# A change to a kernel

A Trainium2 kernel in raw Bass. Each change is traced through the code before it is run; then its result is given, and at the end why.

## The inputs

From the reference program:

~~~python
kernel_name = 'mk_decoder_preln_d1_seqx_r4_e17f54'
~~~

The reference program's inputs, by name, type and shape:

~~~text
x: float32 [4, 512, 512]
ctx_2048: float32 [4, 512, 512]
L0_attn_wq: float32 [512, 2048]
L0_attn_wk: float32 [512, 512]
L0_attn_wv: float32 [512, 512]
L0_attn_wo: float32 [2048, 512]
L0_ffn_Wg: float32 [512, 8]
L0_ffn_W1: float32 [8, 512, 704]
L0_ffn_W3: float32 [8, 512, 704]
L0_ffn_W2: float32 [8, 704, 512]
L0_ffn_sw1: float32 [512, 704]
L0_ffn_sw3: float32 [512, 704]
L0_ffn_sw2: float32 [704, 512]
~~~

## The kernel

This version passes the check below. Parts that the changes do not touch are left out, as marked.

~~~python
import numpy as np
import concourse.bass as bass
from concourse import mybir
from contextlib import ExitStack
NT, D, NB, TB = 16, 512, 4, 4
NG, HG, DH = 8, 4, 64
NE, CAP, HID = 8, 256, 704
EPS = 1e-5
BIG = 1e30
NU = NG * NB
NH = 4 * NU
NP, UP, NR = 17, 11, 6
NEP = NU // 2
# ... lines 14 to 19 stand in the diff
    def wait_ge(self, sem, value):
        if self.seen.get(id(sem), 0) < value:
            self.engine.wait_ge(sem, value)
            self.seen[id(sem)] = value
def slots():
    side = {}
    def plan(s, stage, b, i=0):
        side.setdefault(s, []).append((stage, b, i))
    first = ("route_turn", "cross_turn", "logits", "choose", "place", "cross_product")
    for b in range(NB):
        s = 16 * (b - 1)
        for i in range(TB):
            plan(s - 13 + i if b else s - 3 + i // 2, "stats2", b, i)
            plan(s + 1 + i, "cross_turn", b, i)
            plan(s + 2 + i, "cross_product", b, i)
            plan(s - 1 + i, "cross_round", b, i)
            plan(s + 7 + i // 2, "norm3", b, i)
            plan(s + 9 + i // 2, "route_turn", b, i)
        plan(s - (7 if b else 2), "norm2", b)
# ... lines 39 to 53 left out
def maxima():
    return [8 * (m // 3) + 3 + m % 3 for m in range(NCTX)]
def background():
    return [61 + 4 * j for j in range(NCTX)]
def decoder(nc, x_in, ctx_in, wqkv_in, wo_in, wg_in, wf_in, ident_in, mask_in, rope_in, ksin_in, rank_in, tri_in, out):
    F32, F32R, BF16 = mybir.dt.float32, mybir.dt.float32r, mybir.dt.bfloat16
    I32, U32 = mybir.dt.int32, mybir.dt.uint32
    ALU, ACT, AX = mybir.AluOpType, mybir.ActivationFunctionType, mybir.AxisListType
    with ExitStack() as root:
        scope = [root]
        def sem(name):
            return root.enter_context(nc.semaphore(name))
        def sb(name, shape, dt=F32):
            return scope[-1].enter_context(nc.sbuf_tensor(name, shape, dt))
        bank = [root.enter_context(nc.psum_tensor(f"bank{i}", [128, 512], F32)) for i in range(8)]
        X = sb("X", [128, NT, D])
        XT = [sb(f"XT{b}", [128, 2, 4, 512], F32R) for b in range(2)]
        ident = sb("ident", [128, 128])
# ... lines 72 to 75 left out
        wam = sb("wam", [128, NCTX, 4])
        wsc = sb("wsc", [128, 2, 4 * NCTX])
# ... lines 78 to 88 left out
        ql = sb("ql", [128, 2, 512], F32R)
# ... lines 90 to 134 left out
        Graw = sb("Graw", [128, 4, 8])
        rank = sb("rank", [128, 8])
        tri = sb("tri", [128, 128])
        trib = sb("trib", [128, 128], BF16)
        oneb = sb("oneb", [128, 128], BF16)
        lg = sb("lg", [128, 32])
        le = sb("le", [128, NT * 8])
        lq = sb("lq", [128, 32])
        lp = sb("lp", [128, 32])
        ohb = sb("ohb", [128, 32], BF16)
        cum = sb("cum", [128, 5, 8], BF16)
        sm = sb("sm", [128, 4, 4])
        kp = sb("kp", [128, NT])
        gk = sb("gk", [128, NT])
        gs = sb("gs", [128, NT])
        sidx = sb("sidx", [128, NT], U32)
        gidx = sb("gidx", [128, NT], U32)
        XE = XN[:, :, :].rearrange("p (z i) d -> p z i d", z=2)
# ... lines 153 to 158 stand in the diff
        d_ident, d_tab, d_wq, d_wo, d_kr, d_kt, d_k, d_zero, d_scat, d_out = (
            sem(f"d_{n}") for n in ("ident", "tab", "wq", "wo", "kr", "kt", "k", "zero", "scat", "out"))
        d_q = [sem(f"d_q{i}") for i in range(4)]
        d_ring = [sem(f"d_ring{i}") for i in range(NR)]
        d_cw = [sem(f"d_cw{i}") for i in range(3)]
        d_by = [sem(f"d_by{i}") for i in range(2)]
        d_keep = sem("d_keep")
        d_saved = sem("d_saved")
        d_again = [sem(f"d_again{i}") for i in range(3)]
        d_xe = [sem(f"d_xe{i}") for i in range(2)]
        d_oe = [sem(f"d_oe{i}") for i in range(2)]
        d_g = [sem(f"d_g{i}") for i in range(len(G))]
        p_xt, p_q, p_kv, p_vt, p_s, p_pt, p_pv, p_ao = (
            sem(f"p_{n}") for n in ("xt", "q", "kv", "vt", "s", "pt", "pv", "ao"))
        p_turn, p_prod, p_logits, p_lt, p_place, p_up, p_down = (
            sem(f"p_{n}") for n in ("turn", "prod", "logits", "lt", "place", "up", "down"))
        a_xt, a_wq, a_wo, a_kv, a_kh, a_vh, a_qh, a_exp, a_tmp, a_pt, a_o = (
            sem(f"a_{n}") for n in ("xt", "wq", "wo", "kv", "kh", "vh", "qh", "exp", "tmp", "pt", "o"))
        a_scaled, a_kept = sem("a_scaled"), sem("a_kept")
        a_turn, a_lg, a_const, a_piece, a_silu, a_h, a_oe, a_gate = (
            sem(f"a_{n}") for n in ("turn", "lg", "const", "piece", "silu", "h", "oe", "gate"))
# ... lines 180 to 190 stand in the diff
        turns = [x for x in in_order if x[0] in ("context_turn", "cross_turn", "route_turn", "expert_turn")]
        turns += [("expert_turn", m, i) for m in range(1, NE) for i in range(2)]
        turn_at = {x: n for n, x in enumerate(turns)}
        NCT = 4
        rounds = [x for x in in_order if x[0] == "cross_round"]
        begins = {at: j for j, at in enumerate(background())}
        takes = {at: m for m, at in enumerate(maxima())}
        round_at = {x: n for n, x in enumerate(rounds)}
        six = [x for x in in_order if x[0] in ("cross_product", "logits", "choose", "place")]
        six_at = {x: n for n, x in enumerate(six)}
        off = [0, 128, 384, 768]
        NX = 2 * NB
        def set_of(x):
            return 0 if x < 2 * NB - 1 else x - 6
        def bank_of(u, part):
            return bank[6 + (3 * u + part) % 2]
        def wait_part(need, u, part):
            if u < 0:
# ... lines 209 to 253 left out
        def wait_attention(need):
            need.wait_ge(p_ao, NH)
            need.wait_ge(a_o, NH // 2)
            need.wait_ge(v_x, NH)
            need.wait_ge(g_o, NH // 2)
        def wait_piece(need, m, p):
            need.wait_ge(a_piece, NP * m + p + 1)
            if p % 2:
                need.wait_ge(g_piece, 8 * m + p // 2 + 1)
# ... lines 263 to 273 left out
        def wait_wq(need, ep, part):
# ... lines 275 to 278 left out
            if part == 1:
                need.wait_ge(v_wq, ep + 1)
            else:
                need.wait_ge(g_wq, 2 * ep + part // 2 + 1)
        def wait_wo(need, ep, half):
            need.wait_ge(a_wo, 2 * ep + half + 1)
            if half == 0:
                need.wait_ge(g_wo, ep + 1)
            else:
                need.wait_ge(v_wo, ep + 1)
        def wait_wraw(need, ep):
            for part in range(3):
                wait_wq(need, ep, part)
        def wait_q(need, u):
            need.wait_ge(d_q[u % 4], 256 * (u // 4 + 1))
        def wait_xt(need, t):
            need.wait_ge(a_xt, t)
            need.wait_ge(v_xt, t)
        def wait_bank5(need, h, user):
# ... lines 298 to 312 stand in the diff
            stage, b, i = x
            if stage == "context_turn":
                if b == 0:
                    need.wait_ge(p_kv, NU - 1)
                else:
                    need.wait_ge(p_prod, 4 * b)
            elif stage == "cross_turn":
                if b == 0:
                    need.wait_ge(p_kv, NU)
                elif b == 1:
                    wait_attention(need)
                else:
                    need.wait_ge(p_down, 4 * (b - 1))
            elif stage == "route_turn":
                need.wait_ge(p_prod, b * TB + i + 1)
            elif b == 0:
                need.wait_ge(p_down, 2 * 6)
            elif b == 1:
                need.wait_ge(p_logits, NB)
# ... lines 332 to 334 left out
        def tensor_engine(e):
            need = Once(e)
            def turn_tile(src, ps):
                need.wait_ge(d_ident, 16)
                for c in range(4):
                    last = e.transpose(ps[:, tokens(c)], src[:, tokens(c)], ident[:, :])
                return last
            def first_turn(t, k):
                need.wait_ge(v_xn, t + 1)
                turn_tile(xn[xn_of(t)], bank[k]).then_inc(p_xt, 1)
# ... lines 345 to 348 left out
            def scores(h, qb):
                u, j = divmod(h, 4)
                n = 4 * h + 3 - qb
                ps = bank[n % 2]
                k = max(256, (qb + 1) * 128)
                lhs = QT[:, u % 2, j, tokens(qb)]
                wait_q(need, u)
                need.wait_ge(a_kh, u + 1)
                need.wait_ge(g_kl, u + 1)
                need.wait_ge(d_kt, 16 * (u + 1))
                if n < 2:
                    wait_xt(need, 2 * TB)
                else:
                    need.wait_ge(v_mask, n - 1)
                e.matmul(ps[:, 0:k], lhs, KT[:, u % 2, 0, 0:k], start=True, stop=False)
                e.matmul(ps[:, 0:k], lhs, KT[:, u % 2, 1, 0:k], start=False, stop=True).then_inc(p_s, 1)
            def turn_v(u):
                need.wait_ge(a_kv, u + 1)
                if u >= 2:
# ... lines 368 to 380 stand in the diff
                else:
                    wait_xt(need, 2 * TB)
                for m, (kb, qb) in enumerate(PT_BLOCKS[part]):
                    src = P[:, h % 3, off[qb] + kb * 128:off[qb] + (kb + 1) * 128]
                    last = e.transpose(ps[:, tokens(m)], src, ident[:, :])
                last.then_inc(p_pt, 1)
            def weigh(h):
                u, j = divmod(h, 4)
                ps = bank[5]
                need.wait_ge(a_pt, 3 * h + 3)
                need.wait_ge(v_pt, 3 * h + 3)
                need.wait_ge(a_vh, u + 1)
                need.wait_ge(v_vl, u + 1)
                need.wait_ge(g_pad, 2)
                wait_bank5(need, h + 3, "weigh")
                for kb in range(4):
                    lhs = VS[:, u % 3, kb, :, :].rearrange("p a d -> p (a d)")
                    q = min(kb * 128, 256)
# ... lines 399 to 413 left out
            def attn_out(n):
# ... lines 415 to 417 left out
                ps = bank[7 if late else 5][:, :]
                wait_wo(need, ep, 0)
                need.wait_ge(a_o, 2 * u + 2)
                need.wait_ge(g_o, 2 * u + 2)
# ... lines 422 to 425 left out
                else:
                    need.wait_ge(v_x, n)
# ... lines 428 to 448 left out
            def turn(x):
# ... lines 450 to 464 left out
                elif stage == "cross_turn":
                    need.wait_ge(g_q, round_at["cross_round", b, i] + 1)
# ... lines 467 to 470 left out
                turn_tile(turned_from(x), bank[turn_bank(n)]).then_inc(p_turn, 1)
            def cross_product(b, i):
# ... lines 473 to 477 left out
                for c in range(4):
                    last = three(bank[6][:, :], yh[:, c, tokens(i)], yl[:, c, tokens(i)], CTh[:, c, :], CTl[:, c, :],
                                 c == 0, c == 3)
                last.then_inc(p_prod, 1)
            def logits(b):
# ... lines 483 to 486 left out
                need.wait_ge(g_const, 5)
                wait_bank6(("logits", b, 0))
                for c in range(4):
                    last = three(bank[6][:, :], Gh[:, c, :], Gl[:, c, :], YTh[b % 2][:, c, :], YTl[b % 2][:, c, :],
                                 c == 0, c == 3)
                last.then_inc(p_logits, 1)
            def choose(b):
                need.wait_ge(a_lg, b + 1)
                wait_bank6(("choose", b, 0))
                turn_tile(LG, bank[6]).then_inc(p_lt, 1)
            def place(b):
                need.wait_ge(v_cum, b + 1)
                need.wait_ge(a_const, 2)
                need.wait_ge(g_const, 4)
                wait_bank6(("place", b, 0))
                e.matmul(bank[6][:, 0:32], trib[:, :], ohb[:, :], start=True, stop=False)
                e.matmul(bank[6][:, 0:32], oneb[:, :], cum[:, 0:4, :].rearrange("p i e -> p (i e)"), start=False,
# ... lines 504 to 517 left out
            def ffn(x, k):
# ... lines 519 to 526 left out
                if k < 6:
                    ps = bank[CHUNK_BANK[k % 3]]
# ... lines 529 to 544 left out
                for i in range(2):
                    ps, sl = bank[2 + i][:, :], tokens(i)
# ... lines 547 to 560 left out
            for t in range(TB):
                first_turn(t, t)
            for h in range(-8, NH + 7):
# ... lines 564 to 566 left out
                    scores(h, 3)
                    scores(h, 2)
                if unit < NU:
                    for at in range(3 * k, 3 * k + 2):
                        project(unit, at // 4, at % 4)
                if 0 <= h - 3 < NH:
                    weigh(h - 3)
                if h >= NH - 11:
                    side_slot(h - NH - 15)
                if 0 <= h - 2 < NH:
                    turn_p(h - 2, 0)
                if 0 <= h < NH:
                    scores(h, 1)
                if 0 <= h - 2 < NH:
                    turn_p(h - 2, 1)
                if after_unit and k == 0:
                    turn_v(unit - 1)
                if 0 <= h < NH:
                    scores(h, 0)
                if after_unit and k == 1:
# ... lines 587 to 592 stand in the diff
                    attn_out(h - 7)
                if h < -4:
                    t = h + 12
                    if t >= 6:
# ... lines 597 to 604 stand in the diff
                for k in range(8):
                    side_slot(8 * x + k - 5)
                    ffn(x, k)
            for s in range(8 * (NX - 1) - 5, max(side) + 1):
                side_slot(s)
            for m in range(NE):
                for k in range(8):
                    ffn(NX - 1 + m, k)
                    if k in (1, 2) and m + 1 < NE:
                        turn(("expert_turn", m + 1, k - 1))
            for k in range(8):
                ffn(NX - 1 + NE, k)
        def scalar_engine(e):
            need = Once(e)
            def first_turn(t, k):
                b, i = divmod(t, TB)
                need.wait_ge(p_xt, t + 1)
                if b >= 2:
                    need.wait_ge(p_kv, 13 + b)
                e.activation(XT[b % 2][:, 0, :, tokens(i)], four(bank[k][:, :]), ACT.Copy).then_inc(a_xt, 1)
# ... lines 625 to 643 left out
            def value_hi(u):
                need.wait_ge(p_vt, u + 1)
                if u >= 2:
                    need.wait_ge(v_pt, 12 * u - 15)
                if u >= 3:
                    need.wait_ge(p_pv, 4 * (u - 3) + 4)
                e.activation(VS[:, u % 3, :, 0, :], bank[4][:, 256:512].rearrange("p (i d) -> p i d", i=TB),
                             ACT.Copy).then_inc(a_vh, 1)
            def key_hi(u):
                need.wait_ge(g_k, u + 1)
# ... lines 654 to 656 left out
            def query_hi(u):
                need.wait_ge(g_rot, u + 1)
# ... lines 659 to 667 left out
            def lower_out(h):
                need.wait_ge(p_pv, h + 1)
                need.wait_ge(v_join, h)
                e.activation(Otmp[:, :], bank[5][64:128, :], ACT.Copy).then_inc(a_tmp, 1)
            def pt_hi(h, part):
# ... lines 673 to 675 left out
                e.activation(pt_part(PTh, part), bank[2 + part][:, 0:128 * n].rearrange("p (m n) -> p m n", n=128),
                             ACT.Copy).then_inc(a_pt, 1)
            def scaled(j):
# ... lines 679 to 681 left out
                for c in range(4):
                    k = wsc[:, 1, 4 * j + c:4 * j + c + 1]
                    last = e.activation(y[:, tokens(c)], y[:, tokens(c)], ACT.Copy, scale=k)
                last.then_inc(a_scaled, 1)
            def unscaled(j):
                y = xnx[:, j % 2, :]
                need.wait_ge(g_bq, j + 1)
                for c in range(4):
                    k = wsc[:, 0, 4 * j + c:4 * j + c + 1]
# ... lines 691 to 700 left out
            def turn(x):
# ... lines 702 to 704 left out
                e.activation(turned_into(x)[0], four(bank[turn_bank(n)][:, :]), ACT.Copy).then_inc(a_turn, 1)
            def logits(b):
# ... lines 707 to 711 left out
                e.activation(LG[:, :], bank[6][:, :], ACT.Copy).then_inc(a_lg, 1)
# ... lines 713 to 731 left out
            def ffn(x, k, split):
                m = set_of(x)
                if k < 6:
# ... lines 735 to 742 left out
                    e.activation(hm[0:rows, k % 2, :], bank[CHUNK_BANK[k % 3]][0:rows, 0:256],
# ... lines 744 to 751 left out
                elif k == 7:
                    if NX - 1 <= x < NX - 1 + NE:
                        for i in range(2):
                            need.wait_ge(p_down, 2 * x + i + 1)
                            if m == 1:
                                need.wait_ge(g_t2, len(rounds))
                            else:
                                need.wait_ge(d_oe[i], 16 * (m - 1))
                            e.activation(T2[i], bank[2 + i][:, :], ACT.Copy).then_inc(a_oe, 1)
# ... lines 761 to 763 left out
            for t in range(TB):
                first_turn(t, t)
# ... lines 766 to 768 left out
            for h in range(-8, NH + 7):
# ... lines 770 to 796 left out
                if after_unit and k == 1:
                    key_hi(unit - 1)
                if 0 <= h < NH:
                    exp(h, 0)
                if 0 <= h - 2 < NH:
                    pt_hi(h - 2, 2)
                if after_unit and k == 0:
                    query_hi(unit - 1)
                if 0 <= h - 3 < NH:
                    pair(h - 3)
                if h % 8 == 5 and 0 < h // 8 + 2 <= NSAVE:
                    split_wq(h // 8 + 2, 0)
                if h % 8 == 7 and 0 < h // 8 + 2 <= NSAVE:
                    split_wq(h // 8 + 2, 1)
                if h - 6 in begins:
                    unscaled(begins[h - 6])
                if h - 1 in begins:
                    scaled(begins[h - 1])
                if h < -4:
# ... lines 816 to 822 stand in the diff
            need.wait_ge(d_k, 48)
            need.wait_ge(g_const, 1)
            e.activation(Gh[:, :, 0:8], Graw[:, :, :], ACT.Copy).then_inc(a_const, 1)
            e.activation(trib[:, :], tri[:, :], ACT.Copy).then_inc(a_const, 1)
            for s in (-8, -7, -6):
                side_slot(s)
                for _ in range(min(4, len(pieces))):
                    split_piece(0, pieces.pop(0))
            for x in range(NX - 1):
                for k in range(8):
                    side_slot(8 * x + k - 5)
                    ffn(x, k, x == NX - 2)
            for s in range(8 * (NX - 1) - 5, max(side) + 1):
                side_slot(s)
            need.wait_ge(v_cum, NB)
            e.activation(le[:, :], le[:, :], ACT.Exp).then_inc(a_gate, 1)
            for m in range(NE):
                for k in range(8):
                    ffn(NX - 1 + m, k, True)
# ... lines 842 to 845 left out
        def vector_engine(e):
            need = Once(e)
            own = [0]
            def chain(instruction):
                own[0] += 1
                instruction.then_inc(v_own, 1)
            def after():
                need.wait_ge(v_own, own[0])
# ... lines 854 to 866 left out
            def stats_of(t):
                chain(e.bn_stats(st[:, t, :], X[:, t, :]))
                after()
                chain(e.bn_aggr(mv[:, t, :], st[:, t, :]))
            def normed(dst, t):
                return e.tensor_scalar(dst, X[:, t, :], mv[:, t, 0:1], rstd[:, t:t + 1], ALU.subtract, ALU.mult)
# ... lines 873 to 884 left out
            def first_turn(t, k):
                b, i = divmod(t, TB)
                need.wait_ge(a_xt, t + 1)
                if b >= 2:
                    need.wait_ge(p_kv, 13 + b)
                T = XT[b % 2]
                e.tensor_tensor(T[:, 1, :, tokens(i)], four(bank[k][:, :]), T[:, 0, :, tokens(i)].bitcast(F32),
                                ALU.subtract).then_inc(v_xt, 1)
# ... lines 893 to 906 left out
            def masked(h, qb):
# ... lines 908 to 915 left out
                e.tensor_tensor_reduce(P[:, z, off[qb]:off[qb] + k], bank[n % 2][:, 0:k], mask[:, 512 - k:512], -0.125, BIG,
                                       ALU.add, ALU.min, mn[:, z, qb:qb + 1]).then_inc(v_mask, 1)
            def rotate(u, second, fn):
# ... lines 919 to 921 left out
                if second:
                    need.wait_ge(g_rot, u)
                else:
                    need.wait_ge(a_qh, u)
                    need.wait_ge(g_ql, u)
# ... lines 927 to 929 left out
            def key_cos(u):
# ... lines 931 to 933 left out
                need.wait_ge(g_kl, u)
                e.tensor_tensor(kt1[0:64, :], bank_of(u, 2)[0:64, :], rope[0:64, 0, :], ALU.mult).then_inc(v_k1, 1)
            def value_lo(u):
# ... lines 937 to 939 left out
                e.tensor_tensor(VS[:, u % 3, :, 1, :], bank[4][:, 256:512].rearrange("p (i d) -> p i d", i=TB),
                                VS[:, u % 3, :, 0, :].bitcast(F32), ALU.subtract).then_inc(v_vl, 1)
            def join(h):
                half = slice(64 * (h % 2), 64 * (h % 2) + 64)
                need.wait_ge(a_tmp, h + 1)
                need.wait_ge(g_o, h // 2)
                e.tensor_tensor(Opair[half, :], bank[5][0:64, :], Otmp[:, :], ALU.add).then_inc(v_join, 1)
            def pt_lo(h, part):
                n = len(PT_BLOCKS[part])
                need.wait_ge(a_pt, 3 * h + part + 1)
                need.wait_ge(p_pv, h)
                e.tensor_tensor(pt_part(PTl, part), bank[2 + part][:, 0:128 * n].rearrange("p (m n) -> p m n", n=128),
                                pt_part(PTh, part).bitcast(F32), ALU.subtract).then_inc(v_pt, 1)
            def attn_out(n):
# ... lines 954 to 956 left out
                if n >= 8:
                    need.wait_ge(v_x, n - 7)
                e.tensor_tensor(X[:, t, :], X[:, t, :], bank[7 if n >= NH - 11 else 5][:, :], ALU.add).then_inc(v_x, 1)
            def scales(amax, r, d, least):
                chain(e.tensor_scalar(d, amax, least, None, ALU.max))
                after()
                chain(e.reciprocal(r, d))
                after()
                chain(e.tensor_scalar(r, r, 448.0, None, ALU.mult))
                return e.tensor_scalar(d, d, 1.0 / 448.0, None, ALU.mult)
            def rounded(n, y, r):
                q = T2[n % 2]
                chain(e.tensor_tensor(four(y), four(y), r.unsqueeze(2).to_broadcast([128, 4, 128]), ALU.mult))
                after()
                if n < 2:
                    need.wait_ge(p_kv, NU)
                else:
                    need.wait_ge(g_t2, n - 1)
                chain(e.tensor_scalar(q.bitcast(U32), y.bitcast(U32), 0x7F800000, None, ALU.bitwise_and))
                after()
                e.tensor_scalar(q, q, 2.0 ** -6, 1.5 * 2.0 ** 20, ALU.max, ALU.mult).then_inc(v_q, 1)
            def context_max(m):
# ... lines 979 to 986 stand in the diff
                need.wait_ge(a_scaled, j + 1)
                if j < 2:
                    need.wait_ge(d_zero, 16 * NT)
                else:
                    need.wait_ge(g_bq, j - 1)
                e.tensor_scalar(q.bitcast(U32), y.bitcast(U32), 0x7F800000, None, ALU.bitwise_and).then_inc(v_bm, 1)
            def large_steps_of(j):
                q = Zb[:, j % 2, :]
                need.wait_ge(v_bm, j + 1)
                e.tensor_scalar(q, q, 2.0 ** -6, 1.5 * 2.0 ** 20, ALU.max, ALU.mult).then_inc(v_bq, 1)
            def cross_round(b, i):
                t = b * TB + i
                y = T1[t % 3]
                if t < 3:
                    need.wait_ge(p_kv, NU)
                    need.wait_ge(g_ql, NU)
                else:
                    need.wait_ge(p_turn, turn_at["cross_turn", (t - 3) // TB, (t - 3) % TB] + 1)
# ... lines 1005 to 1007 left out
                if b:
                    need.wait_ge(g_q, round_at["cross_round", b - 1, i] + 1)
                chain(e.tensor_reduce(aam[:, i, :], four(y), AX.X, ALU.max, apply_absolute_value=True))
# ... lines 1011 to 1014 left out
            def turn_lo(x):
# ... lines 1016 to 1019 left out
                e.tensor_tensor(l, four(bank[turn_bank(n)][:, :]), h.bitcast(F32), ALU.subtract).then_inc(v_turn, 1)
            def cross_add(b, i):
                t = b * TB + i
                need.wait_ge(p_prod, t + 1)
                e.tensor_tensor(X[:, t, :], X[:, t, :], bank[6][:, :], ALU.add).then_inc(v_x2, 1)
# ... lines 1025 to 1035 left out
            def wide(v):
                return v.unsqueeze(2).to_broadcast([128, 4, 8])
            def choose(b):
                e3 = le[:, b * 32:b * 32 + 32].rearrange("p (i e) -> p i e", e=8)
                rk = rank[:, :].unsqueeze(1).to_broadcast([128, 4, 8])
                need.wait_ge(p_lt, b + 1)
                after()
                e.tensor_copy(l3, bank[6][:, :].rearrange("p (i n) -> p i n", i=4)[:, :, 0:8]).then_inc(v_lt, 1)
                need.wait_ge(v_lt, b + 1)
                chain(e.tensor_reduce(mx, l3, AX.X, ALU.max))
# ... lines 1046 to 1052 left out
                chain(e.tensor_reduce(em, q3, AX.X, ALU.min))
# ... lines 1054 to 1057 left out
                if b == 0:
                    need.wait_ge(g_const, 4)
# ... lines 1060 to 1065 left out
            def place(b):
# ... lines 1067 to 1070 left out
                e.tensor_tensor(p3, bank[6][:, 0:32].rearrange("p (i e) -> p i e", e=8), q3, ALU.mult).then_inc(v_place, 1)
                need.wait_ge(v_place, b + 1)
                chain(e.tensor_reduce(ps_, p3, AX.X, ALU.add))
# ... lines 1074 to 1083 left out
            def side_slot(s):
                ends = []
                for x in side.get(s, ()):
                    stage, b, i = x
                    if stage == "stats2":
                        need.wait_ge(v_x, last_x(b * TB + i) + 1)
# ... lines 1090 to 1126 left out
            def ffn(x, k, split):
                m = set_of(x)
                if k < 6:
# ... lines 1130 to 1134 left out
                    e.tensor_tensor(hm[0:rows, k % 2, :], hm[0:rows, k % 2, :], bank[CHUNK_BANK[k % 3]][up, cols],
# ... lines 1136 to 1143 left out
                elif k == 7:
                    if not NX - 1 <= x < NX - 1 + NE:
                        for i in range(2):
# ... lines 1147 to 1151 left out
                            e.tensor_tensor(X[:, t, :], X[:, t, :], bank[2 + i][:, :], ALU.add).then_inc(v_x3, 1)
# ... lines 1153 to 1155 left out
            def gates():
                e3 = le[:, :].rearrange("p (t e) -> p t e", e=8)
                need.wait_ge(a_gate, 1)
                chain(e.tensor_reduce(gs[:, :], e3, AX.X, ALU.add))
# ... lines 1160 to 1163 left out
            def combine(t):
# ... lines 1165 to 1168 left out
                e.scalar_tensor_tensor(X[:, t, :], G[k], gk[:, t:t + 1], X[:, t, :], ALU.mult, ALU.add).then_inc(v_out, 1)
# ... lines 1170 to 1173 left out
                first_norm(t)
            for t in range(TB):
                first_turn(t, t)
            split_wq_lo(0)
            for t in range(TB, 2 * TB):
                first_stats(t)
            rstd_of(slice(TB, 2 * TB))
            for t in range(TB, 2 * TB):
                first_norm(t)
            pieces = list(range(NP))
            for h in range(-8, NH + 7):
                unit, k = divmod(h + 8, 4)
                after_unit = 0 < unit <= NU
                if h == 0:
                    split_wo_lo(0)
                if 0 <= h - 1 < NH:
                    inverse_sums(h - 1)
                if h >= 0 and h % 8 == 0 and 0 < h // 8 + 1 <= NSAVE:
# ... lines 1192 to 1198 stand in the diff
                if h - 3 in begins:
                    large_steps_of(begins[h - 3])
                if 0 <= h < NH:
                    masked(h, 3)
                    masked(h, 2)
                if after_unit and k == 0:
                    key_cos(unit - 1)
                if after_unit and k == 1:
                    value_lo(unit - 1)
                if unit < NU and k == 2:
                    rotate(unit, 0, 1)
                if h >= 15 and h % 8 == 7 and h // 8 < NEP:
                    split_wo_lo(h // 8)
                if h >= NH - 11:
                    side_slot(h - NH - 15)
                if 0 <= h < NH:
                    masked(h, 1)
                if 0 <= h - 3 < NH:
                    join(h - 3)
                if 0 <= h - 2 < NH:
                    pt_lo(h - 2, 0)
                if unit < NU and k == 3:
                    rotate(unit, 1, 1)
                if 0 <= h < NH:
                    masked(h, 0)
                if 0 <= h - 2 < NH:
                    pt_lo(h - 2, 1)
                    pt_lo(h - 2, 2)
                if unit < NU and k in (1, 2):
                    rotate(unit, k - 1, 0)
                if 0 <= h - 7 < NH:
                    attn_out(h - 7)
                if h < -4:
                    t = h + 12
                    first_turn(t, (4, 5, 0, 1)[t - TB])
                elif h < 0:
                    first_stats(2 * h + 16)
                    first_stats(2 * h + 17)
                if h == -1:
                    rstd_of(slice(2 * TB, 4 * TB))
# ... lines 1239 to 1245 stand in the diff
            for s in (-8, -7, -6):
                side_slot(s)
                for _ in range(min(4, len(pieces))):
                    split_piece(0, pieces.pop(0))
            for x in range(NX - 1):
                for k in range(8):
                    side_slot(8 * x + k - 5)
                    ffn(x, k, x == NX - 2)
            for s in range(8 * (NX - 1) - 5, max(side) + 1):
                side_slot(s)
            gates()
            for m in range(NE):
                for k in range(8):
                    ffn(NX - 1 + m, k, True)
                    if k in (1, 2) and m + 1 < NE:
                        turn_lo(("expert_turn", m + 1, k - 1))
            todo = list(range(NT))
            after()
# ... lines 1264 to 1267 left out
        def gpsimd_engine(e):
            need = Once(e)
            def split_wq_lo(ep, part):
# ... lines 1271 to 1276 left out
                e.tensor_tensor(Wl[:, :, cols], Wraw[:, :, cols], Wh[:, :, cols].bitcast(F32),
                                ALU.subtract).then_inc(g_wq, 1)
            def split_wo_lo(ep):
                need.wait_ge(a_wo, 2 * ep + 1)
                need.wait_ge(p_ao, 8 * ep)
                e.tensor_tensor(Ol[:, 0, :], Oraw[:, 0, :], Oh[:, 0, :].bitcast(F32), ALU.subtract).then_inc(g_wo, 1)
            def normalised(h):
                z = h % 3
                need.wait_ge(v_ri, h + 1)
                for qb in range(4):
                    n = (qb + 1) * 128
                    pq = P[:, z, off[qb]:off[qb] + n]
                    e.tensor_tensor(pq, pq, ri[:, z, qb:qb + 1].to_broadcast([128, n]), ALU.mult).then_inc(g_norm, 1)
            def rotate(u):
# ... lines 1291 to 1293 left out
                e.tensor_tensor(qcs[:, 1, :], qcs[:, 1, :], q2s[:, 0, :], ALU.add).then_inc(g_rot, 1)
            def query_lo(u):
# ... lines 1296 to 1298 left out
                e.tensor_tensor(ql[:, :, :], qcs[:, :, :], qh[:, :, :].bitcast(F32), ALU.subtract).then_inc(g_ql, 1)
            def rotate_key(u):
# ... lines 1301 to 1303 left out
                e.tensor_tensor(krot[rows, :], krot[rows, :], ksin[rows, :], ALU.mult).then_inc(g_ks, 1)
                need.wait_ge(v_k1, u + 1)
                need.wait_ge(g_ks, u + 1)
                e.tensor_tensor(kt1[rows, :], kt1[rows, :], krot[rows, :], ALU.add).then_inc(g_k, 1)
            def key_lo(u):
# ... lines 1309 to 1311 left out
                e.tensor_tensor(KT[0:64, u % 2, 1, :], kt1[0:64, :], KT[0:64, u % 2, 0, :].bitcast(F32),
                                ALU.subtract).then_inc(g_kl, 1)
            def pair(h):
                u, j = divmod(h, 4)
                if j % 2:
# ... lines 1317 to 1321 left out
                    e.tensor_tensor(OTl[:, c, :], Opair[:, :], OTh[:, c, :].bitcast(F32), ALU.subtract).then_inc(g_o, 1)
            def rounded(n, y, d):
                q = T2[n % 2]
                need.wait_ge(v_q, n + 1)
                e.tensor_tensor(y, y, q, ALU.add).then_inc(g_own, 1)
                need.wait_ge(g_own, n + 1)
                e.tensor_tensor(y, y, q, ALU.subtract).then_inc(g_t2, 1)
                need.wait_ge(g_t2, n + 1)
                e.tensor_tensor(four(y), four(y), d.unsqueeze(2).to_broadcast([128, 4, 128]), ALU.mult).then_inc(g_q, 1)
# ... lines 1331 to 1338 left out
            def scatter(b):
                need.wait_ge(v_idx, b + 1)
                need.wait_ge(d_zero, 16 * NT)
                for i in range(TB):
                    e.indirect_dma_start(
                        xd, bass.IndirectOffsetOnAxis(ap=sidx[:, b * TB + i:b * TB + i + 1], axis=0), XN[:, i, :], None,
# ... lines 1345 to 1352 left out
            def split_piece(m, p):
                if p % 2:
# ... lines 1355 to 1357 left out
                    e.tensor_tensor(l, RW[:, (NP * m + p) % NR, :], h.bitcast(F32), ALU.subtract).then_inc(g_piece, 1)
# ... lines 1359 to 1365 left out
            def gather(t):
# ... lines 1367 to 1372 left out
                e.indirect_dma_start(G[k], None, oe,
                                     bass.IndirectOffsetOnAxis(ap=gidx[:, t:t + 1], axis=0)).then_inc(d_g[k], 16)
            e.memset(Zb[:, 0, :], 0.0).then_inc(g_zero, 1)
            e.memset(PTh[:, 1152:1280].bitcast(F32), 0.0).then_inc(g_pad, 1)
            e.memset(PTl[:, 1152:1280].bitcast(F32), 0.0).then_inc(g_pad, 1)
# ... lines 1378 to 1380 left out
            for h in range(-8, NH + 7):
# ... lines 1382 to 1384 left out
                    split_wo_lo(0)
                for part, at in ((0, -10), (2, -7)):
                    ep, rest = divmod(h - at, 8)
                    if rest == 0 and 0 < ep <= NSAVE:
                        split_wq_lo(ep, part)
                if h >= 15 and h % 8 == 7 and h // 8 < NEP:
                    split_wo_lo(h // 8)
                if after_unit and k == 1:
                    query_lo(unit - 1)
                if 0 <= h - 1 < NH:
                    normalised(h - 1)
                if after_unit and k == 0:
                    rotate_key(unit - 1)
                if after_unit and k == 2:
                    key_lo(unit - 1)
                if h >= NH - 11:
                    side_slot(h - NH - 15)
                if 0 <= h - 3 < NH:
# ... lines 1403 to 1412 stand in the diff
                    background_subtract(begins[h - 5])
                if h > NH + 2:
                    for _ in range(2):
                        split_piece(0, pieces.pop(0))
            wait_attention(need)
            e.memset(Gh[:, :, :].bitcast(F32), 0.0).then_inc(g_const, 1)
            e.memset(Gl[:, :, :].bitcast(F32), 0.0).then_inc(g_const, 1)
            e.memset(oneb[:, :], 1.0).then_inc(g_const, 1)
            e.memset(cum[:, 0, :], 0.0).then_inc(g_const, 1)
            need.wait_ge(a_const, 1)
            need.wait_ge(g_const, 2)
            e.tensor_tensor(Gl[:, :, 0:8], Graw[:, :, :], Gh[:, :, 0:8].bitcast(F32), ALU.subtract).then_inc(g_const, 1)
            for s in (-8, -7, -6):
                side_slot(s)
                for _ in range(min(4, len(pieces))):
                    split_piece(0, pieces.pop(0))
            for x in range(NX - 1):
                for k in range(8):
# ... lines 1431 to 1440 left out
        def sync_engine(e):
# ... lines 1442 to 1470 left out
            def turn_keys(u):
                need.wait_ge(a_kv, u + 1)
                need.wait_ge(g_k, u)
                e.dma_start(krot[0:32, :], kvs[32:64, :]).then_inc(d_kr, 16)
                e.dma_start(krot[32:64, :], kvs[0:32, :]).then_inc(d_kr, 16)
            def place_queries(u, lo):
                if lo:
                    need.wait_ge(g_ql, u + 1)
# ... lines 1479 to 1482 left out
                for j in range(HG):
                    for a in range(2):
                        row = 64 * lo + 32 * a
                        e.dma_start(QT[row:row + 32, u % 2, j, :].bitcast(F32),
                                    (ql if lo else qh)[32 * j:32 * j + 32, a, :].bitcast(F32)).then_inc(d_q[u % 4], 16)
            def double_keys(u):
                need.wait_ge(a_kh, u + 1)
                need.wait_ge(g_kl, u + 1)
# ... lines 1491 to 1495 left out
            def load_background(m):
                if 2 <= m < NCTX:
                    need.wait_ge(v_cmax, m - 1)
                elif NCTX <= m < NCTX + 2:
                    need.wait_ge(p_xt, NT)
                elif m > NCTX + 1:
                    need.wait_ge(d_keep, 16 * (m - NCTX - 1))
                else:
                    need.wait_ge(p_xt, 2 * TB)
                e.dma_start(xnx[:, m % 2, :], ctxv[m % NCTX]).then_inc(d_by[m % 2], 16)
# ... lines 1506 to 1517 left out
            def load_piece():
# ... lines 1519 to 1523 left out
                if j < NR:
                    need.wait_ge(p_kv, NU)
                    need.wait_ge(d_keep, 16 * NCTX)
# ... lines 1527 to 1536 left out
            def side_slot(s):
                for x in side.get(s, ()):
                    stage, b, i = x
                    t = b * TB + i
                    if stage == "context_turn" and t + 3 < NCTX:
# ... lines 1542 to 1544 left out
            def store(t):
# ... lines 1546 to 1549 left out
                e.dma_start(ov[t], X[:, t, :]).then_inc(d_out, 16)
            for i in range(TB):
                e.dma_start(X[:, i, :], xv[0, :, i, :]).then_inc(d_x[i], 16)
            e.dma_start(ident[:, :], ident_in).then_inc(d_ident, 16)
            load_wq(0)
            for b in range(1, NB):
                e.dma_start(X[:, b * TB:(b + 1) * TB, :], xv[b]).then_inc(d_x[TB + b], 16)
# ... lines 1557 to 1562 left out
            for h in range(-8, NH + 7):
# ... lines 1564 to 1571 left out
                    double_keys(unit - 1)
                if h % 8 == 3 and 0 < h // 8 + 2 <= NSAVE:
                    load_wq(h // 8 + 2)
                if h % 8 == 4 and 0 < h // 8 + 1 < NSAVE:
                    save_wq(h // 8 + 1)
                for part, at in ((0, -10), (1, -9), (2, -8)):
                    ep, rest = divmod(h - at, 8)
                    if rest == 0 and NSAVE < ep < NEP:
                        load_saved(ep, part)
                if h >= 0 and h % 8 == 0 and 0 < h // 8 < NEP:
                    load_wo(h // 8)
                if h >= NH - 11:
                    side_slot(h - NH - 15)
                if h == 0:
                    load_background(0)
                    load_background(1)
                if takes.get(h - 1, NCTX) < NCTX - 2:
                    load_background(takes[h - 1] + 2)
                if h - 7 in begins:
# ... lines 1591 to 1596 stand in the diff
                if h == NH - 8:
                    for t in range(3):
                        load_cw(t)
                if h == NH:
                    for _ in range(NR):
                        load_piece()
                if h > NH + 2:
                    load_piece()
                    load_piece()
                    pieces -= 2
            wait_attention(need)
            e.dma_start(Graw[:, :, :], wg_in).then_inc(d_k, 16)
            e.dma_start(rank[:, :], rank_in).then_inc(d_k, 16)
            e.dma_start(tri[:, :], tri_in).then_inc(d_k, 16)
            for s in (-8, -7, -6):
                side_slot(s)
                for _ in range(min(4, pieces)):
                    load_piece()
                    pieces -= 1
# ... lines 1616 to 1650 left out
def kernel(**inputs):
# ... lines 1652 to 1664 left out
    wq, wk, wv, wo = (a[f"L0_attn_{n}"] for n in ("wq", "wk", "wv", "wo"))
    halves = [[64 * j + 32 * a + n for j in range(4) for n in range(32)] for a in range(2)]
    wqkv = np.stack([kc(np.concatenate([wq[:, 256 * g:256 * g + 256][:, halves[0] + halves[1]], wk[:, 64 * g:64 * g + 64],
                                        wv[:, 64 * g:64 * g + 64]], axis=1)) for g in range(NG)])
    wog = np.stack([kc(wo[256 * g:256 * g + 256]) for g in range(NG)])
# ... lines 1670 to 1676 left out
    arrays = {
        "x": np.ascontiguousarray(a["x"].reshape(2048, 512)),
        "ctx": np.ascontiguousarray(a["ctx_2048"].reshape(2048, 512)),
        "wqkv": wqkv, "wo": wog,
        "wg": kc(a["L0_ffn_Wg"]), "wf": pieces,
        "ident": np.eye(128, dtype=f), "mask": mask,
# ... lines 1683 to 1687 left out
    args = [nc.dram_tensor(f"in_{k}", v.shape, mb.dt.float32, kind="ExternalInput").ap() for k, v in arrays.items()]
    o = nc.dram_tensor("out", (2048, 512), mb.dt.float32, kind="ExternalOutput").ap()
# ... lines 1690 to 1692 left out
~~~

## The check

Each version is built for the chip and then run in the instruction-level simulator with its race detector on. The run must end, and the outputs must be finite and agree with the reference within bounds. A version can fail by a data race, a semaphore race, a deadlock, NaN or inf, wrong values, a read of memory that it has not written, or a refusal by the build. The simulator fills memory that was never written with NaN and refuses most reads of bytes that still belong to an earlier tile.

## Change 1, to the kernel above

~~~diff
--- before.py
+++ after.py
@@ -14,6 +14,7 @@
 CHUNK_BANK = (4, 5, 7)
 NCTX = 16
 NSAVE = NG
+AT_PEAK = 46
 class Once:
     def __init__(self, engine):
         self.engine, self.seen = engine, {}
@@ -153,6 +154,7 @@
         xd = nc.dram_tensor("xd", (NE * CAP, D), F32).ap()
         kept = nc.dram_tensor("kept", (NCTX * 128, D), F32).ap()
         saved = nc.dram_tensor("saved", (NSAVE, 2, 128, 4, 384), F32).ap()
+        peak = nc.dram_tensor("peak", (4 * NCTX,), F32).ap()
         oe = nc.dram_tensor("oe", (NE * CAP, D), F32).ap()
         G = [XN[:, k, :] for k in range(TB)] + CW + T1
         d_x = [sem(f"d_x{i}") for i in range(TB + NB)]
@@ -180,11 +182,12 @@
         v_own, v_xn, v_xt, v_wq, v_wo, v_ri, v_mask, v_ra, v_rb, v_k1, v_vl, v_join, v_pt, v_x = (
             sem(f"v_{n}") for n in ("own", "xn", "xt", "wq", "wo", "ri", "mask", "ra", "rb", "k1", "vl", "join", "pt", "x"))
         v_bm, v_bq, g_badd, g_bq = sem("v_bm"), sem("v_bq"), sem("g_badd"), sem("g_bq")
+        p_cmax, v_peak, d_peak = sem("p_cmax"), sem("v_peak"), [sem("d_peak_out"), sem("d_peak_in")]
         v_cmax, v_cscale, v_q, v_turn, v_x2, v_xn3, v_lt, v_cum, v_place, v_idx, v_piece, v_hm, v_h, v_x3, v_out = (
             sem(f"v_{n}") for n in ("cmax", "cscale", "q", "turn", "x2", "xn3", "lt", "cum", "place", "idx", "piece",
                                     "hm", "h", "x3", "out"))
-        g_own, g_pad, g_wq, g_wo, g_norm, g_rot, g_ql, g_ks, g_k, g_kl, g_o, g_zero, g_call, g_t2, g_q, g_const, g_piece = (
-            sem(f"g_{n}") for n in ("own", "pad", "wq", "wo", "norm", "rot", "ql", "ks", "k", "kl", "o", "zero", "call", "t2", "q",
+        g_own, g_pad, g_wq, g_wo, g_norm, g_rot, g_ql, g_ks, g_k, g_kl, g_o, g_zero, g_t2, g_q, g_const, g_piece = (
+            sem(f"g_{n}") for n in ("own", "pad", "wq", "wo", "norm", "rot", "ql", "ks", "k", "kl", "o", "zero", "t2", "q",
                                     "const", "piece"))
         side = slots()
         in_order = [x for s in sorted(side) for x in side[s]]
@@ -298,15 +301,11 @@
             if user == "attn_out":
                 need.wait_ge(a_tmp, h - 2)
                 need.wait_ge(v_join, h - 2)
-            elif user == "first_turn":
-                need.wait_ge(v_x, h - 6)
             elif h == 3:
                 wait_xt(need, 6)
             elif h < 8 or h - 8 >= NH - 11:
                 need.wait_ge(a_tmp, h - 3)
                 need.wait_ge(v_join, h - 3)
-            elif 52 <= h - 1 < 60:
-                wait_xt(need, h - 44)
             else:
                 need.wait_ge(v_x, h - 7)
         def wait_turn_free(need, x):
@@ -368,13 +367,20 @@
                     need.wait_ge(v_pt, 12 * u - 18)
                 else:
                     wait_xt(need, 5)
+                if 4 * u - 4 > AT_PEAK:
+                    need.wait_ge(v_peak, 1)
                 need.wait_ge(d_ident, 16)
                 for i in range(TB):
                     last = e.transpose(bank[4][:, 256 + 64 * i:320 + 64 * i], kvs[64:128, tokens(i)], ident[64:128, 64:128])
                 last.then_inc(p_vt, 1)
+            def turn_maxima():
+                need.wait_ge(v_cmax, NCTX)
+                e.transpose(bank[4][0:64, 256:384], wam[:, :, :].rearrange("p i c -> p (i c)"), ident[:, :]).then_inc(p_cmax, 1)
             def turn_p(h, part):
                 ps = bank[2 + part]
                 need.wait_ge(g_norm, 4 * h + 4)
+                if part == 0 and 51 <= h < 59:
+                    wait_xt(need, h - 42)
                 if h:
                     need.wait_ge(a_pt, 3 * (h - 1) + part + 1)
                     need.wait_ge(v_pt, 3 * (h - 1) + part + 1)
@@ -587,6 +593,8 @@
                     need.wait_ge(v_vl, unit)
                 if 0 <= h - 2 < NH:
                     turn_p(h - 2, 2)
+                if h == AT_PEAK:
+                    turn_maxima()
                 if unit < NU:
                     project(unit, (3 * k + 2) // 4, (3 * k + 2) % 4)
                 if 0 <= h - 7 < NH:
@@ -597,8 +605,9 @@
                         wait_xt(need, t - 5)
                     first_turn(t, (4, 5, 0, 1)[t - TB])
                 if 52 <= h < 60:
-                    wait_bank5(need, h, "first_turn")
-                    first_turn(h - 44, 5)
+                    need.wait_ge(a_pt, 3 * (h - 2) + 1)
+                    need.wait_ge(v_pt, 3 * (h - 2) + 1)
+                    first_turn(h - 44, 2)
             for s in (-8, -7, -6):
                 side_slot(s)
             for x in range(NX - 1):
@@ -816,7 +825,7 @@
                     t = h + 12
                     first_turn(t, (4, 5, 0, 1)[t - TB])
                 if 52 <= h < 60:
-                    first_turn(h - 44, 5)
+                    first_turn(h - 44, 2)
                 if h > NH + 2:
                     for _ in range(2):
                         split_piece(0, pieces.pop(0))
@@ -979,8 +988,11 @@
                 need.wait_ge(d_by[m % 2], 16 * (m // 2 + 1))
                 e.tensor_reduce(wam[:, m, :], four(xnx[:, m % 2, :]), AX.X, ALU.max,
                                 apply_absolute_value=True).then_inc(v_cmax, 1)
+            def context_peak():
+                need.wait_ge(p_cmax, 1)
+                e.tensor_reduce(wsc[0:64, 1, 0:1], bank[4][0:64, 256:384], AX.X, ALU.max).then_inc(v_peak, 1)
             def context_scales():
-                need.wait_ge(g_call, 1)
+                need.wait_ge(d_peak[1], 16)
                 scales(wsc[:, 0, :], wsc[:, 1, :], wsc[:, 0, :], 1e-6).then_inc(v_cscale, 1)
             def steps_of(j):
                 y, q = xnx[:, j % 2, :], Zb[:, j % 2, :]
@@ -1192,7 +1204,9 @@
                     split_wq_lo(h // 8 + 1)
                 if h in takes:
                     context_max(takes[h])
-                if h == 49:
+                if h == AT_PEAK + 1:
+                    context_peak()
+                if h == AT_PEAK + 5:
                     context_scales()
                 if h - 2 in begins:
                     steps_of(begins[h - 2])
@@ -1239,7 +1253,7 @@
                 if 51 <= h < 59:
                     first_norm(h - 43)
                 if 52 <= h < 60:
-                    first_turn(h - 44, 5)
+                    first_turn(h - 44, 2)
                 if h > NH + 2:
                     for _ in range(2):
                         split_piece(0, pieces.pop(0))
@@ -1403,10 +1417,6 @@
                     pair(h - 3)
                 if unit < NU and k == 3:
                     rotate(unit)
-                if h == 45:
-                    need.wait_ge(v_cmax, NCTX)
-                    e.partition_all_reduce(wsc[:, 0, :], wam[:, :, :].rearrange("p i c -> p (i c)"), 128,
-                                           bass.bass_isa.ReduceOp.max).then_inc(g_call, 1)
                 if h - 4 in begins:
                     background_add(begins[h - 4])
                 if h - 5 in begins:
@@ -1591,6 +1601,12 @@
                     keep(begins[h - 7])
                 if h in begins:
                     load_background(NCTX + begins[h])
+                if h == AT_PEAK + 2:
+                    need.wait_ge(v_peak, 1)
+                    e.dma_start(peak.unsqueeze(1), wsc[0:64, 1, 0:1]).then_inc(d_peak[0], 16)
+                if h == AT_PEAK + 3:
+                    need.wait_ge(d_peak[0], 16)
+                    e.dma_start(wsc[:, 0, :], peak.partition_broadcast(128)).then_inc(d_peak[1], 16)
                 if 8 <= h < 24:
                     need.wait_ge(g_zero, 1)
                     e.dma_start(xdz[h - 8], Zb[:, 0, :]).then_inc(d_zero, 16)
~~~

### Trace

1. The diff in order.
 - `AT_PEAK = 46`; a DRAM vector `peak` of 64 floats; semaphores `p_cmax`, `v_peak`, `d_peak[0..1]`; `g_call` goes.
 - `wait_bank5` loses its `first_turn` user and its `52 <= h - 1 < 60` arm.
 - `turn_v` may wait `v_peak`; new `turn_maxima` writes `bank[4][0:64, 256:384]`.
 - `turn_p` part 0 gains a `wait_xt`; late `first_turn` moves from bank 5 to bank 2 on three engines.
 - `context_peak` on VectorE reads bank 4 into `wsc[0:64, 1, 0:1]`; `context_scales` waits `d_peak[1]` and moves from h=49 to h=51.
 - GpSimd loses `partition_all_reduce`; the sync queue gains two DMAs, at h=48 and h=49.

2. Who writes `wam` before the transpose? `maxima()` gives 3, 4, 5, 11, ... and for m=15 the value 8*5+3 = 43. `turn_maxima` at h=46 waits `v_cmax` 16, so all sixteen reductions are complete. The operand is [128, 64] fp32, the identity is [128, 128], and the output is [64, 128]: 512 bytes per partition, inside one bank. `d_ident` was awaited by earlier transposes. The operands are legal.

3. Do the values survive the new route? Output partition is 4m+c and the free dimension holds 128 old partitions. The max gives one number per 4m+c. `peak.unsqueeze(1)` takes the 64 numbers in that order, and `partition_broadcast(128)` fills `wsc[:, 0, :]` with 64 columns per partition, which is what the all-reduce left. `scales` uses the same operands as before. The values agree.

4. Are the DMAs ordered? At h=48 the queue waits `v_peak` 1; at h=49 it waits `d_peak[0]` 16, the full increment, before reading DRAM. The Trainium skill's DMA page says the full 16 means the data has landed. `context_scales` waits `d_peak[1]` 16. Its reciprocal overwrites column 0 of `wsc[:, 1, :]` only after that chain, so the first DMA's source read is over. This closes.

5. Does the bank 5 change leave a hole? For trip H, `weigh(H-3)` calls `wait_bank5(H, "weigh")`. At H=53 the removed arm would have waited for xt 9; now the code waits `v_x` 46, covering `attn_out(45)` of trip 52. Tile 8 no longer touches bank 5. Closed by `need.wait_ge(v_x, h - 7)`.

6. Bank 2 as the new home. At h=52 PE waits `a_pt` and `v_pt` at 3*50+1 = 151, so both readers of `turn_p(50, 0)` are finished before `first_turn(8, 2)`. At h=53 `turn_p(51, 0)` waits xt 51-42 = 9, covering tile 8. At a middle trip, h=56, head 54 waits 12; tile 11 was turned at h=55. The last tile, 15, is at h=59, and head 58 at h=60 waits 16. `first_norm(8)` is at h=51, ahead of its turn. VectorE follows ScalarE through `a_xt`. Bank 2 is serialised, and no wait here points forward.

7. Can the new waits deadlock? PE at h=46 needs VectorE's h=43. VectorE at h=47 needs PE's h=46. PE's `turn_v(13)` at h=48 (4*13-4 = 48 > 46) needs VectorE's h=47. The sync queue at h=48 needs the same. VectorE at h=51 needs sync's h=49. These five point backward in trip number, so no cycle shows through them.

8. Are the bytes of bank 4 free at h=46? `turn_v(12)` ran at h=44 and uses columns 256:512. At h=45 (unit 13, k=1) PE waits `v_vl` 13, so `value_lo(12)` has read it, and `value_hi(12)` before it, since `value_lo` subtracts its result. Byte-wise the columns are free. The next writer, `turn_v(13)`, waits `v_peak`. Byte-wise this closes.

9. Who else uses bank 4 then? `turn_p(h - 2, 2)` writes `bank[2 + part]`, which is bank 4. PT blocks of the causal 4x4 layout total 10, and the padding from column 1152 with the other 256 columns for values indicates that part 2 holds two, columns 0:256. At h=46 PE issues `turn_p(44, 2)`, which increments `p_pt`, and directly after it `turn_maxima`, whose only wait is the long-satisfied `v_cmax`. `pt_hi(44, 2)` on ScalarE reads bank 4 when that `p_pt` arrives, and `pt_lo(44, 2)` on VectorE after it. Question: does anything order those reads against the `turn_maxima` write? The write waits on no `a_pt` or `v_pt` of head 44; the copy's increment comes from the transpose before `turn_maxima`. ScalarE's `exp(46, 0)` hangs on `scores(46, 0)`, also issued before it. No printed edge exists either way; the head of `pt_hi` (lines 673 to 675) is left out, but no printed consumer of `p_cmax` exists on ScalarE.

10. Do disjoint columns excuse it? The Trainium skill's PSUM page says two engines on one bank and quadrant at once collide even at disjoint columns, and that guarding must be by bank. Partitions 0-63 overlap the reads' quadrants 0 and 1. The neighbouring code respects this: `turn_v(12)` waits `v_pt` 12*12-18 = 126, all readers through head 41, although its columns never meet part 2's; `value_hi(12)` waits `v_pt` 129 for the same reason. `turn_maxima` has no counterpart.

11. The read side: could `turn_p(45, 2)` at h=47 write bank 4 under `context_peak`? `scores(47, 1)` has n=190 and waits `v_mask` 189, which is `masked(47, 3)`, queued on VectorE after `context_peak`; the skill gives VectorE a strict FIFO. `turn_p(45, 2)` follows that score on PE. `pt_hi(44, 2)` is ordered before it by `pt_lo(44, 2)`. This side closes.

12. Weighing: values, bank 2, bank 5, DMAs and waits all hold. What remains is the bank 4 pair of step 9. In time, ScalarE is probably still behind the mask and exp of head 46 while the short transpose finishes, so an overlap need not occur on a given schedule; but nothing orders the pair, and a detector that goes by semaphores and banks should report it. The forecast is a PSUM bank conflict between `turn_maxima` and the part 2 copies of head 44, with real doubt whether the schedule hides it.

Verdict before the run: it fails with a data race (chance of passing: 42 in 100).

### Result

The version failed with a data race.

~~~text
PsumBankConflict: PSUM bank conflict (core 0): Activation READ(bank4) and the earlier PE WRITE(bank4) both use PSUM bank 4, partitions 0-31, and nothing orders them: the earlier instruction is PE instruction #1989 and engine Activation is only synchronized with PE instructions through #1988.
Prior Instruction I-2705 :  PE Matmult wait:S[v_cmax]>=16 out=[dt.float32@bank4_set+256:[[512, 64], [1, 128]]] in=[dt.float32@ident_set:[[128, 128], [1, 128]], dt.float32@wam_set:[[64, 128], [1, 64]]] start_tensor_calc=True stop_tensor_calc=True is_transpose=True tile_size=(128, 64) tile_position=(0, 0)  update:S[p_cmax]++1
Current Instruction I-12315 : ACT Activation wait:S[p_pt]>=135 out=[dt.float32r@PTh_set+640:[[1536, 128], [256, 2], [1, 128]]] in=[dt.float32@bank4_set:[[512, 128], [1, 256]], 0, 1, 0] func=ActivationFunctionType.Copy  update:S[a_pt]++1
~~~

## Trying a fix

Step 9 found it: PE #1989, waiting `v_cmax` 16, is `turn_maxima`; the Activation read waiting `p_pt` 135 = 3*44+3 is `pt_hi(44, 2)`, ordered only through #1988. The repair to try makes `turn_maxima` wait for both readers: `a_pt` and `v_pt` at 3*(AT_PEAK-2)+3.

~~~diff
--- before.py
+++ after.py
@@ -376,4 +376,6 @@
             def turn_maxima():
                 need.wait_ge(v_cmax, NCTX)
+                need.wait_ge(a_pt, 3 * (AT_PEAK - 2) + 3)
+                need.wait_ge(v_pt, 3 * (AT_PEAK - 2) + 3)
                 e.transpose(bank[4][0:64, 256:384], wam[:, :, :].rearrange("p i c -> p (i c)"), ident[:, :]).then_inc(p_cmax, 1)
             def turn_p(h, part):
~~~

Both waits are for 135, the counts that `pt_hi(44, 2)` and `pt_lo(44, 2)` raise after reading bank 4, and `turn_v(12)`'s readers were awaited a trip earlier. The new risk is a deadlock: PE now stops inside trip 46 for same-trip work, but the printed work before those copies needs only matmuls PE has already issued. A later conflict at bank 2, or in the two DMAs, could still show; the trace found those ordered. Chance of passing: 86 in 100.

The patched version passed the check.

The run confirms that waiting for both part 2 readers of head 44 removes the conflict and that the same-trip waits do not deadlock; it was a simulator run, not one on a chip. The patch cures the fault. PE's remaining trip 46 work now comes after those copies. The `v_pt` wait alone would likely do, since `pt_lo` itself waits `a_pt` 135. The two waits could also stand at the call under `if h == AT_PEAK:`.

## Why change 1 failed

The deciding rule comes from the message and the Trainium skill's PSUM page: two engines on one bank and quadrant must be ordered, whatever the columns. Before the change the maxima went through `partition_all_reduce` in SBUF, and `turn_v` and `turn_p` waited for earlier part 2 readers.

The PSUM page also says the hardware does not arbitrate: an overlap raises an error, and colliding reads mostly return wrong data. A run on a chip would be harmed wherever the two overlap in time; none was made.

The trace in hindsight. Step 9 decided it, and step 10 supplied the bank rule. Step 9 inferred the 256 columns of part 2, since `PT_BLOCKS` is left out, and did not see the head of `pt_hi`; the message settles both, printing an input of 256 columns of bank 4 and a ScalarE with no order behind the new write, so no left-out wait of `pt_hi` orders the pair. Step 12's doubt, that the schedule might hide the pair, was a guess about timing: the message objects to missing synchronisation. Steps 7 and 11 hold: the patched version ran to the end, and the `context_peak` side raised nothing.

To carry over. When an access to a shared PSUM bank is added, even to spare columns, check it against every other engine's reads and writes of that bank and quadrant, including those released by a semaphore increment issued just before the new access.
